# A change to a kernel

A Trainium2 kernel in raw Bass. Each change is traced through the code before it is run; then its result is given, and at the end why.

## The inputs

The reference program's inputs, by name, type and shape:

~~~text
L0_attn_x: float32 [4, 1024, 1024]
L0_attn_wq_w: float32 [1024, 1024]
L0_attn_wq_b: float32 [1024]
L0_attn_wk_w: float32 [1024, 256]
L0_attn_wk_b: float32 [256]
L0_attn_wv_w: float32 [1024, 256]
L0_attn_wv_b: float32 [256]
L0_attn_wo_w: float32 [1024, 1024]
L0_attn_wo_b: float32 [1024]
L0_ffn_router_w: float32 [4, 1024]
L0_ffn_A: float32 [4, 16, 1024]
L0_ffn_B: float32 [4, 1024, 16]
L0_c: float32 [4, 1024]
L0_wmod: float32 [1024, 6144]
~~~

## The kernel

This version passes the check below. Parts that the changes do not touch are left out, as marked.

~~~python
from contextlib import ExitStack
import concourse.bass as bass
from concourse import mybir
ALU = mybir.AluOpType
ACT = mybir.ActivationFunctionType
F32 = mybir.dt.float32
F32R = mybir.dt.float32r
BF16 = mybir.dt.bfloat16
AX_X = mybir.AxisListType.X
P = 128
EPS = 1e-5
GATE_FLOOR = 0.25
def is_int(i, value):
    return isinstance(i, int) and i == value
def adaln_block(nc, x, w_q, w_k, w_v, w_o, b_q, b_k, b_v, b_o, lora_in, lora_out, c_t, w_mod, ident_in, earlier_in, out):
    NTOK, D = x.shape
    NB = c_t.shape[2]
    S = NTOK // NB
    KT = D // P
    NKV = w_k.shape[1]
    HD = 32
    REP = D // NKV
    G = NKV // HD
# ... lines 24 to 29 left out
    NIT = NB * G
    q_hi_d = nc.dram_tensor("q_hi_d", (NIT, P, S), F32, kind="Internal").ap()
# ... lines 32 to 35 left out
    att_d = nc.dram_tensor("att_d", (NIT, P, S), F32, kind="Internal").ap()
# ... lines 37 to 48 left out
def project(nc, x, w_q, w_k, w_v, b_q, b_k, b_v, c_t, w_mod, ident_in, ident,
            q_hi_d, q_lo_d, k_hi_d, k_lo_d, v_d, mod_raw_d, mod_gate_d):
    NTOK, D = x.shape
    NB = c_t.shape[2]
    KT = D // P
    NKV = w_k.shape[1]
    KVT = NKV // P
    HD = 32
    G = NKV // HD
    NW = D + 2 * NKV
    BLK = 512
    HALF = 256
# ... lines 61 to 64 left out
    SLOTS = 4
# ... lines 66 to 93 left out
    with ExitStack() as ctx:
        def sb(name, shape, dt):
            return ctx.enter_context(nc.sbuf_tensor(name, shape, dt))
        def sem(name):
            return ctx.enter_context(nc.semaphore(name))
# ... lines 99 to 126 left out
        t_ps = ctx.enter_context(nc.psum_tensor("t_ps", [P, 2, 512], F32))
        o_ps = ctx.enter_context(nc.psum_tensor("o_ps", [P, OBANKS, 512], F32))
        m_ps = ctx.enter_context(nc.psum_tensor("m_ps", [P, 512], F32))
# ... lines 130 to 158 left out
        with nc.Block() as block:
# ... lines 160 to 235 left out
            def _(act):
# ... lines 237 to 239 left out
                def weights():
                    for ch in range(W_CHUNKS):
                        slot, kt = ch % SLOTS, ch // 2
# ... lines 243 to 247 left out
                def do(i, b, par, evs, vec):
                    for ev in evs:
                        if ev[0] == "stats":
                            half = i * 2 + (2 + ev[1])
                            act.wait_ge(stats_done, half + 1)
                            nc.scalar.activation(std[:, :], mv[:, :, 1], ACT.Sqrt, bias=eps[:, 0:1])\
                              .then_inc(std_done, 1)
                        elif ev[0] == "turn":
                            hf, kt = ev[1:]
                            tile = i * (2 * KT) + ((2 + hf) * KT + kt)
                            if kt == 0 and hf == 0 and not is_int(i, -1):
                                act.wait_ge(o_ready, i * NG)
                            act.wait_ge(h_ready, tile + 1)
                            nc.scalar.copy(h_hi[:, 1 - par, kt, hf * HALF:(hf + 1) * HALF], h_f[:, kt % 2, :])\
                              .then_inc(h_hi_done, 1)
                        elif ev[0] == "group" and ev[1] < QK:
                            g = ev[1]
                            act.wait_ge(o_taken, i * NG + (g + 1))
                            act.wait_ge(qk_out[g % 2], i * (32 * QK // 2) + 32 * (g // 2))
                            nc.scalar.copy(o_hi[:, g % 2, :], o_f[:, g % 2, :]).then_inc(o_hi_done, 1)
# ... lines 268 to 271 left out
            def _(pool):
                def weights():
                    for ch in range(W_CHUNKS):
                        slot, kt = ch % SLOTS, ch // 2
# ... lines 276 to 279 left out
                def do(i, b, par, evs, vec):
                    for ev in evs:
                        if ev[0] == "turn":
                            hf, kt = ev[1:]
                            tile = i * (2 * KT) + ((2 + hf) * KT + kt)
                            cols = slice(hf * HALF, (hf + 1) * HALF)
                            pool.wait_ge(h_hi_done, tile + 1)
                            nc.gpsimd.tensor_tensor(h_lo[:, 1 - par, kt, cols], h_f[:, kt % 2, :],
                                                    h_hi[:, 1 - par, kt, cols].bitcast(F32), ALU.subtract)\
                              .then_inc(h_lo_done, 1)
                        elif ev[0] == "group" and ev[1] < QK:
                            g = ev[1]
                            pool.wait_ge(o_hi_done, i * QK + (g + 1))
                            nc.gpsimd.tensor_tensor(o_lo[:, g % 2, :], o_f[:, g % 2, :],
                                                    o_hi[:, g % 2, :].bitcast(F32), ALU.subtract)\
                              .then_inc(o_lo_done, 1)
# ... lines 296 to 299 left out
            def _(dve):
                nc.vector.memset(eps[:, :], EPS)
                dve.wait_ge(c_exp, 1)
                nc.vector.tensor_scalar(cr[:, :, :], ce[:, :, :], 1.0, None, ALU.add).then_inc(c_step, 1)
                dve.wait_ge(c_step, 1)
                nc.vector.reciprocal(ce[:, :, :], cr[:, :, :]).then_inc(c_step, 1)
                dve.wait_ge(c_step, 2)
                nc.vector.tensor_tensor(cr[:, :, :], cs[:, :, :], ce[:, :, :], ALU.mult).then_inc(c_step, 1)
                dve.wait_ge(c_step, 3)
                nc.vector.tensor_copy(c_rep[:, :, :].rearrange("p k (b r) -> p k b r", b=NB),
                                      cr[:, :, :].unsqueeze(3).broadcast_to([P, KT, NB, 8])).then_inc(c_done, 1)
                def do(i, b, par, evs, vec):
                    for ev in evs:
                        if ev[0] == "stats":
                            half = i * 2 + (2 + ev[1])
                            dve.wait_ge(x_in, half * 16 + 16)
                            for t in range(HT):
                                for c in range(2):
                                    last = nc.vector.bn_stats(stats[:, t, c, :], xn[:, t, c * 512:(c + 1) * 512])
                            last.then_inc(ln_step, 1)
                            dve.wait_ge(ln_step, half * 2 + 1)
                            dve.sem_inc(waited, 1)
                            for t in range(HT):
                                last = nc.vector.bn_aggr(mv[:, t, :], stats[:, t, :, :].rearrange("p c s -> p (c s)"))
                            last.then_inc(stats_done, 1)
                        elif ev[0] == "norm":
                            half = i * 2 + (2 + ev[1])
                            dve.wait_ge(std_done, half + 1)
                            nc.vector.reciprocal(rstd[:, :], std[:, :]).then_inc(ln_step, 1)
                            dve.wait_ge(ln_step, half * 2 + 2)
                            for t in range(HT):
                                last = nc.vector.tensor_scalar(xn[:, t, :], xn[:, t, :], mv[:, t, 0:1],
                                                               rstd[:, t:t + 1], ALU.subtract, ALU.mult)
                            last.then_inc(xn_ready, 1)
                        elif ev[0] == "turn":
# ... lines 335 to 346 left out
                            at = b + par
                            nc.vector.tensor_scalar(h_f[:, kt % 2, :], t_ps[:, kt % 2, 0:HALF],
                                                    scale1[:, kt, bass.ds(at, 1)], shift[:, kt, bass.ds(at, 1)],
                                                    ALU.mult, ALU.add).then_inc(h_ready, 1)
                        elif ev[0] == "group":
                            g = ev[1]
                            dve.wait_ge(o_ready, i * NG + (g + 1))
                            bank = (par * NG + g) % OBANKS
                            if g < QK:
                                if not (is_int(i, 0) and g < 2):
                                    dve.wait_ge(o_lo_done, i * QK + (g - 1))
                                nc.vector.tensor_scalar(o_f[:, g % 2, :], o_ps[:, bank, :], bias_qk[:, g:g + 1],
                                                        None, ALU.add).then_inc(o_taken, 1)
                            else:
                                v = g - QK
                                dve.wait_ge(v_out[v % 2], i * (16 * VG // 2) + 16 * (v // 2))
                                nc.vector.tensor_tensor(v_f[:, v % 2, :], o_ps[:, bank, 0:NKV], bias_v[:, :],
                                                        ALU.add).then_inc(o_taken, 1)
                        elif ev == ("mod", 1):
# ... lines 366 to 373 left out
                            nc.vector.scalar_tensor_tensor(mmax[:, :], mrow[:, :], 0.0, mmax[:, :], ALU.is_ge, ALU.mult)
                            nc.vector.scalar_tensor_tensor(mmin[:, :], mrow[:, :], 0.0, mmin[:, :], ALU.is_lt, ALU.mult)\
                              .then_inc(row_step, 1)
                            dve.wait_ge(row_step, vec * 3 + 3)
                            nc.vector.tensor_tensor(mgate[:, :], mmax[:, :], mmin[:, :], ALU.add).then_inc(row_ready, 1)
# ... lines 379 to 381 left out
            def _(pe):
                pe.wait_ge(c_done, 1)
                for ch in range(MOD_CHUNKS):
                    pe.wait_ge(stage_in[ch % SLOTS], 16 * (ch // SLOTS + 1))
                    w = stage[:, ch % SLOTS, :].rearrange("p (k n) -> p k n", k=KT)
                    for kt in range(KT):
                        last = nc.tensor.matmul(m_ps[:, ch * NB:(ch + 1) * NB], w[:, kt, :], cr[:, kt, :],
                                                start=(kt == 0), stop=(kt == KT - 1))
                    last.then_inc(stage_used, 1)
                def do(i, b, par, evs, vec):
                    for ev in evs:
                        if ev[0] == "turn":
# ... lines 394 to 397 left out
                            if not (is_int(i, -1) and hf == 0 and kt < 2):
                                pe.wait_ge(h_ready, tile - 1)
                            for t in range(HT):
                                last = nc.tensor.transpose(t_ps[:, kt % 2, t * P:(t + 1) * P],
                                                           xn[:, t, kt * P:(kt + 1) * P], ident[:, :])
                            last.then_inc(turned, 1)
                        elif ev[0] == "group":
# ... lines 405 to 407 left out
                            if not (is_int(i, 0) and g < OBANKS):
                                pe.wait_ge(o_taken, i * NG + (g - OBANKS + 1))
                            bank = (par * NG + g) % OBANKS
                            for kt in range(KT):
                                for n, (h, w) in enumerate(((h_hi, w_hi), (h_hi, w_lo), (h_lo, w_hi))):
                                    begin, end = kt == 0 and n == 0, kt == KT - 1 and n == 2
                                    if g < QK:
                                        last = nc.tensor.matmul(o_ps[:, bank, :], w[:, kt, g * P:(g + 1) * P],
                                                                h[:, par, kt, :], start=begin, stop=end)
                                    else:
                                        v = g - QK
                                        last = nc.tensor.matmul(o_ps[:, bank, 0:NKV],
                                                                h[:, par, kt, v * P:(v + 1) * P],
                                                                w[:, kt, D + NKV:NW], start=begin, stop=end)
                            last.then_inc(o_ready, 1)
                        elif ev[0] == "mod":
                            part = ev[1]
                            if part == 0 and not (is_int(vec, 0)):
                                pe.wait_ge(row_ready, vec)
                            for s in range(SLOTS):
                                pe.wait_ge(stage_in[s], vec * 32 + (stage_base[s] + 16 * (part + 1)))
                                for j in range(4):
                                    last = nc.tensor.matmul(m_ps[32 * j:32 * j + 32, 0:HALF],
                                                            c_rep[:, part * SLOTS + s, :],
                                                            stage[:, s, j * HALF:(j + 1) * HALF],
                                                            start=(part == 0 and s == 0),
                                                            stop=(part == 1 and s == SLOTS - 1))
                                last.then_inc(stage_used, 1)
                stage_base = [16 * MOD_CHUNKS // SLOTS + sum(16 if ch % 2 == 0 else 32 for ch in range(W_CHUNKS)
                                                             if ch % SLOTS == s) for s in range(SLOTS)]
                do(-1, -1, 1, FIRST, None)
                pe.wait_ge(w_lo_done, W_CHUNKS)
                blocks(pe, do)
def attend(nc, w_o, ident, wo_hi, wo_lo, q_hi_d, q_lo_d, k_hi_d, k_lo_d, v_d, att_d):
    NIT, _, S = q_hi_d.shape
    HD = 32
    REP = P // HD
    KT = w_o.shape[0] // P
    D = w_o.shape[1]
# ... lines 447 to 479 stand in the diff
        def ps(name, shape):
# ... lines 481 to 498 stand in the diff
        a_sb = sb("a_sb", [P, 2, QW], F32)
        wo_st = sb("wo_st", [P, D], F32)
        st_ps = ps("st_ps", [P, 2, QW])
# ... lines 502 to 508 stand in the diff
        wo_lo_done = sem("wo_lo_done")
        consts = sem("consts")
        s_ready = sem("s_ready")
        max_done = sem("max_done")
        m_step = sem("m_step")
        m_made = sem("m_made")
        m_ready = sem("m_ready")
# ... lines 516 to 522 stand in the diff
        den_taken = sem("den_taken")
# ... lines 524 to 578 stand in the diff
                nc.gpsimd.memset(m_parts[:, :, :, :], 0.0)
                nc.gpsimd.tensor_copy(ident_b[:, :], ident[:, :]).then_inc(consts, 1)
                def split(n):
                    if not is_int(n, 0):
                        pool.wait_ge(wo_lo_done, n)
                    pool.dma_start(wo_st[:, :], w_o[bass.ds(n * P, P), :]).then_inc(wo_in, 16)
                    pool.wait_ge(wo_in, n * 16 + 16)
                    hi = wo_hi[:, bass.ds(n, 1), :].rearrange("p k n -> p (k n)")
                    lo = wo_lo[:, bass.ds(n, 1), :].rearrange("p k n -> p (k n)")
                    nc.gpsimd.tensor_copy(hi, wo_st[:, :]).then_inc(wo_hi_done, 1)
                    pool.wait_ge(wo_hi_done, n + 1)
                    nc.gpsimd.tensor_tensor(lo, wo_st[:, :], hi.bitcast(F32), ALU.subtract).then_inc(wo_lo_done, 1)
# ... lines 591 to 667 stand in the diff
                    dve.wait_ge(m_step, base + 3)
# ... lines 669 to 794 stand in the diff
    NB = mod_raw_d.shape[1]
    G = att_d.shape[0] // NB
    E = 4
    ER = lora_out.shape[0]
    R = ER // E
    LORA_SCALE = 4.0
    NT = NTOK // P
    TPB = NT // NB
    HW = 512
    XR = 8
    with ExitStack() as ctx:
        def sb(name, shape, dt):
            return ctx.enter_context(nc.sbuf_tensor(name, shape, dt))
        def ps(name, shape):
            return ctx.enter_context(nc.psum_tensor(name, shape, F32))
        def sem(name):
            return ctx.enter_context(nc.semaphore(name))
        ga = sb("ga", [P, NB, D], F32)
        up = sb("up", [ER, NB, D], F32)
# ... lines 814 to 821 left out
        ones = sb("ones2", [P, P], F32R)
# ... lines 823 to 842 left out
        total = sb("total", [P, 1], F32)
# ... lines 844 to 880 left out
        def slots(eng, do):
            for t in range(TPB):
                do(t, 0, t)
            with eng.Fori(1, NB) as b:
# ... lines 885 to 889 left out
        def tile_of(slot, b, t, lag):
            if isinstance(slot, int) and not 0 <= slot - lag < NT:
# ... lines 892 to 895 left out
        with nc.Block() as block:
            @block.sync
            def _(sp):
# ... lines 899 to 909 left out
                def do(slot, b, t):
                    now = tile_of(slot, b, t, 0)
                    if now:
                        T, b, t = now
                        u = t % 2
                        if not (is_int(T, 0) or is_int(T, 1)):
                            sp.wait_ge(a_lo_done, T - 1)
                        src = att_d.rearrange("i p s -> (i p) s")[bass.ds(b * (G * P), G * P), t * P:(t + 1) * P]
                        sp.dma_start(a_f[:, u, :, :], src.rearrange("(k p) s -> p k s", p=P)).then_inc(a_in[u], 16)
                        if not (isinstance(T, int) and T < 4):
                            sp.wait_ge(x1_ready, T - 3)
                        sp.dma_start(x_sb[:, t % 4, :], x[bass.ds(T * P, P), :]).then_inc(x_in[t % 4], 16)
                def both(slot, b, t):
                    do(slot, b, t)
                    old = tile_of(slot, b, t, LAG)
                    if old:
                        T, _, t = old
                        sp.wait_ge(y_ready, T * 2 + 2)
                        sp.dma_start(out[bass.ds(T * P, P), :], x1[:, t % XR, :]).then_inc(y_out[t % XR], 16)
# ... lines 929 to 933 left out
                def do(slot, b, t):
                    now = tile_of(slot, b, t, 0)
                    if now:
                        T, b, t = now
                        u = t % 2
                        pool.wait_ge(a_hi_done, T + 1)
                        nc.gpsimd.tensor_tensor(a_lo[:, u, :, :], a_f[:, u, :, :], a_hi[:, u, :, :].bitcast(F32),
                                                ALU.subtract).then_inc(a_lo_done, 1)
                slots(pool, do)
            @block.scalar
            def _(act):
                def do(slot, b, t):
                    now = tile_of(slot, b, t, 0)
                    if now:
                        T, _, tt = now
                        u = tt % 2
                        act.wait_ge(a_in[u], (T - u) * 8 + 16)
                        if not (is_int(T, 0) or is_int(T, 1)):
                            act.wait_ge(o_ready, T * 2 - 2)
                        nc.scalar.copy(a_hi[:, u, :, :], a_f[:, u, :, :]).then_inc(a_hi_done, 1)
                    now = tile_of(slot, b, t, 2)
                    if now:
                        act.wait_ge(var_done, now[0] + 1)
                        nc.scalar.activation(std[:, :], mv[:, 1:2], ACT.Sqrt, bias=eps[:, 0:1]).then_inc(std_done, 1)
                    now = tile_of(slot, b, t, 3)
                    if now:
                        act.wait_ge(low_ready, now[0] + 1)
                        nc.scalar.activation(ex[:, :], low[:, :], ACT.Exp).then_inc(ex_done, 1)
                    now = tile_of(slot, b, t, 2)
                    if now:
                        T, bb, tt = now
                        act.wait_ge(prep, 3)
                        act.wait_ge(turned, T + 1)
                        for kt in range(KT):
                            last = nc.scalar.activation(h_t[:, tt % 2, kt, :], t_ps[:, kt * P:(kt + 1) * P],
                                                        ACT.Identity, bias=batch(shift2, bb)[:, kt:kt + 1],
                                                        scale=batch(scale2, bb)[:, kt:kt + 1])
                        last.then_inc(h_ready, 1)
                    now = tile_of(slot, b, t, 3)
                    if now:
                        T, _, tt = now
                        act.wait_ge(gmid_turned, T + 1)
                        nc.scalar.copy(gmid_t[:, tt % 2, :], g_ps[0:ER, MID_T]).then_inc(gmid_taken, 1)
# ... lines 977 to 980 left out
            def _(dve):
# ... lines 982 to 996 left out
                def do(slot, b, t):
                    now = tile_of(slot, b, t, 2)
                    if now:
# ... lines 1000 to 1009 left out
                        for c in range(2):
                            last = nc.vector.bn_stats(stats[:, c, :], xs[:, c * HW:(c + 1) * HW])
# ... lines 1012 to 1061 left out
                def add(now, half):
                    T, _, tt = now
                    cols = slice(half * HW, (half + 1) * HW)
                    dve.wait_ge(d_ready, T * 2 + (half + 1))
                    nc.vector.tensor_tensor(x1[:, tt % XR, cols], d_ps[:, :], x1[:, tt % XR, cols], ALU.add)\
                      .then_inc(y_ready, 1)
# ... lines 1068 to 1168 left out
~~~

## The check

Each version is built for the chip and then run in the instruction-level simulator with its race detector on. The run must end, and the outputs must be finite and agree with the reference within bounds. A version can fail by a data race, a semaphore race, a deadlock, NaN or inf, wrong values, a read of memory that it has not written, or a refusal by the build. The simulator fills memory that was never written with NaN and refuses most reads of bytes that still belong to an earlier tile.

## Change 1, to the kernel above

~~~diff
--- before.py
+++ after.py
@@ -447,33 +447,48 @@
     SCALE = float(HD) ** -0.5
     QW = 512
     NQW = S // QW
+    HEADS = REP // NQW
+    NPAIR = NIT * REP // HEADS
     NKT = S // P
-    STEPS = NQW * NKT
+    STEPS = NKT
     TILES = STEPS * REP
     STACK = 3 * HD
     ROWS = STACK + 3
-    PT = NKT
+    QR = 4
     SUMMED = 6
     SUMS = SUMMED - 1
+    RAWS = NKT - SUMMED
     LATE_DEN = 3
     DIVIDE = 4
+    PIECES = 4
     LATE = 3
     ring = []
-    for j in range(REP):
+    for jj in range(HEADS):
         for t in range(NKT):
-            if j and t == LATE:
-                ring.append(("m", j - 1))
-            ring.append(("s", j, t))
-    ring.append(("m", REP - 1))
+            if t == LATE:
+                ring.append(("m", jj - 1))
+            ring.append(("s", jj, t))
     NRING = len(ring)
-    PLAN = {s: [] for s in range(STEPS)}
-    per_step = [3, 3, 2, 3, 3, 2, 3, 3, 3, 2, 2, 3, 3]
-    at = 0
-    for s, n in enumerate(per_step):
-        PLAN[s + 2] = list(range(at, at + n))
+    NS = HEADS * NKT
+    assert NRING % 2 == 0
+    AHEAD = 7
+    order = [(1, e) for e in range(AHEAD, NRING)] + [(2, e) for e in range(AHEAD)]
+    per_step = [2, 2, 3, 2, 2, 2, 3, 2]
+    PLAN, at = [], 0
+    for n in per_step:
+        PLAN.append(order[at:at + n])
         at += n
-    assert at == NRING - 1
-    PLAN[STEPS - 1] = [NRING - 1]
+    assert at == NRING
+    def exists(pair, e):
+        if isinstance(pair, int):
+            if ring[e] == ("m", -1):
+                return 1 <= pair <= NPAIR
+            return pair < NPAIR
+        return True
+    def s_index(e):
+        return sum(x[0] == "s" for x in ring[:e + 1])
+    def below(i, value):
+        return isinstance(i, int) and i < value
     with ExitStack() as ctx:
         def sb(name, shape, dt):
             return ctx.enter_context(nc.sbuf_tensor(name, shape, dt))
@@ -481,18 +496,18 @@
             return ctx.enter_context(nc.psum_tensor(name, shape, F32))
         def sem(name):
             return ctx.enter_context(nc.semaphore(name))
-        q_st = sb("q_st", [ROWS, 2, REP, S], F32R)
+        q_st = sb("q_st", [ROWS, QR, HEADS, S], F32R)
         k_st = sb("k_st", [ROWS, 2, S], F32R)
         v_sb = sb("v_sb", [P, 2, NKT, HD], F32)
-        p_t = sb("p_t", [P, PT, REP, QW], F32)
+        p_t = sb("p_t", [P, NKT, REP, QW], F32)
+        p_sum = sb("p_sum", [P, 2, REP, QW], F32)
         ones = sb("ones", [P, HD], F32)
         ident_b = sb("ident_b", [P, P], BF16)
-        mx = sb("mx", [P, 2, NKT], F32)
+        mx = sb("mx", [P, HEADS, NKT], F32)
         rest1 = sb("rest1", [P, NKT], F32)
         rest2 = sb("rest2", [P, NKT], F32)
-        m_parts = sb("m_parts", [P, 2, NKT, P], BF16)
+        m_parts = sb("m_parts", [P, HEADS, NKT, P], BF16)
         num_sb = sb("num_sb", [P, QW], F32)
-        p_sum = sb("p_sum", [P, 2, REP, QW], F32)
         den_t = sb("den_t", [P, QW // 32, 32], F32)
         rden_c = sb("rden_c", [P, QW // 32], F32)
         rden = sb("rden", [P, QW], F32)
@@ -502,7 +517,8 @@
         s_ps = ps("s_ps", [P, 2, S])
         num_ps = ps("num_ps", [P, QW])
         den_ps = ps("den_ps", [P, QW])
-        qk_in = [sem(f"qk_in{u}") for u in range(2)]
+        q_in = [sem(f"q_in{u}") for u in range(QR)]
+        k_in = [sem(f"k_in{u}") for u in range(2)]
         v_in = [sem(f"v_in{u}") for u in range(2)]
         wo_in = sem("wo_in")
         wo_hi_done = sem("wo_hi_done")
@@ -516,7 +532,8 @@
         m_put = sem("m_put")
         st_ready = sem("st_ready")
         exp_done = sem("exp_done")
-        pv_done = sem("pv_done")
+        num_done = sem("num_done")
+        den_done = sem("den_done")
         sum_done = sem("sum_done")
         sum_used = sem("sum_used")
         num_taken = sem("num_taken")
@@ -524,55 +541,64 @@
         rden_step = sem("rden_step")
         a_ready = sem("a_ready")
         a_out = [sem(f"a_out{u}") for u in range(2)]
-        def iterations(eng, do):
-            do(0, 0, True, True)
-            do(1, 1, False, True)
-            with eng.Fori(1, NIT // 2 - 1) as n:
-                do(n * 2, 0, False, True)
-                do(n * 2 + 1, 1, False, True)
-            do(NIT - 2, 0, False, True)
-            do(NIT - 1, 1, False, False)
-        def s_count(r):
-            return sum(e[0] == "s" for e in ring[:r])
-        def m_count(r):
-            return sum(e[0] == "m" for e in ring[:r])
-        NS, NM = s_count(NRING), m_count(NRING)
+        def pairs(eng, do):
+            for pair in range(QR):
+                do(pair, pair, pair // 2)
+            with eng.Fori(1, NPAIR // QR - 1) as n:
+                for slot in range(QR):
+                    do(n * QR + slot, slot, n * 2 + slot // 2)
+            for pair in range(NPAIR - QR, NPAIR):
+                do(pair, pair % QR, pair // 2)
+        def start(do):
+            for e in range(NRING):
+                do(0, 0, e)
+            for e in range(AHEAD):
+                do(1, 1, e)
         with nc.Block() as block:
             @block.sync
             def _(sp):
-                def load_qk(it, u):
+                def load_q(pair, slot):
                     for row, src in ((0, q_hi_d), (1, q_lo_d), (2, q_hi_d)):
-                        sp.dma_start(q_st[row * HD:(row + 1) * HD, u, :, :].bitcast(F32),
-                                     src.rearrange("i (j d) s -> (i j) d s", d=HD)[bass.ds(it * REP, REP)]
-                                     .rearrange("j d s -> d j s")).then_inc(qk_in[u], 16)
+                        sp.dma_start(q_st[row * HD:(row + 1) * HD, slot, :, :].bitcast(F32),
+                                     src.rearrange("i (j d) s -> (i j) d s", d=HD)[bass.ds(pair * HEADS, HEADS)]
+                                     .rearrange("j d s -> d j s")).then_inc(q_in[slot], 16)
+                def load_k(it, u):
                     for row, src in ((0, k_hi_d), (1, k_hi_d), (2, k_lo_d)):
                         sp.dma_start(k_st[row * HD:(row + 1) * HD, u, :].bitcast(F32), src[bass.ds(it * HD, HD), :])\
-                          .then_inc(qk_in[u], 16)
+                          .then_inc(k_in[u], 16)
                 def load_v(it, u):
                     sp.dma_start(v_sb[:, u, :, :], v_d.rearrange("i p t c -> (i p) t c")[bass.ds(it * P, P)])\
                       .then_inc(v_in[u], 16)
-                def store(half, par, it):
-                    sp.wait_ge(a_ready, half + 1)
-                    sp.dma_start(att_d.rearrange("i p s -> (i p) s")[bass.ds(it * P, P), par * QW:(par + 1) * QW],
-                                 a_sb[:, par, :]).then_inc(a_out[par], 16)
-                load_qk(0, 0)
+                def store(pair, slot):
+                    par = slot % 2
+                    sp.wait_ge(a_ready, pair + 1)
+                    for h in range(NQW):
+                        sp.dma_start(att_d.rearrange("i p s -> (i p) s")[bass.ds(pair * (HEADS * HD), HEADS * HD),
+                                                                         h * QW:(h + 1) * QW],
+                                     a_sb[h * HEADS * HD:(h + 1) * HEADS * HD, par, :]).then_inc(a_out[par], 16)
+                load_k(0, 0)
+                load_q(0, 0)
+                load_q(1, 1)
                 load_v(0, 0)
-                load_qk(1, 1)
-                def do(it, u, first, more):
-                    if not first:
-                        store(it * 2 - 1, 1, it - 1)
-                    if more:
-                        if not first:
-                            sp.wait_ge(pv_done, it * STEPS)
+                load_q(2, 2)
+                def do(pair, slot, it):
+                    u = slot // 2
+                    if not below(pair, 1):
+                        sp.wait_ge(st_ready, pair * TILES)
+                    if slot % 2 == 0 and not is_int(it, NIT - 1):
+                        load_k(it + 1, 1 - u)
+                    if below(pair, NPAIR - QR + 1) or not isinstance(pair, int):
+                        load_q(pair + (QR - 1), (slot + QR - 1) % QR)
+                    if not below(pair, 1):
+                        store(pair - 1, (slot - 1) % QR)
+                    if slot % 2 == 1 and not is_int(it, NIT - 1):
+                        if not below(pair, 2):
+                            sp.wait_ge(num_done, (pair - 1) * STEPS)
                         load_v(it + 1, 1 - u)
-                    store(it * 2, 0, it)
-                    if more and not is_int(it, NIT - 2):
-                        sp.wait_ge(st_ready, it * TILES + TILES)
-                        load_qk(it + 2, u)
-                iterations(sp, do)
-                store(2 * NIT - 1, 1, NIT - 1)
+                pairs(sp, do)
+                store(NPAIR - 1, QR - 1)
                 for u in range(2):
-                    sp.wait_ge(a_out[u], 16 * NIT)
+                    sp.wait_ge(a_out[u], 16 * NQW * NPAIR // 2)
             @block.gpsimd
             def _(pool):
                 nc.gpsimd.memset(ones[:, :], 1.0)
@@ -591,77 +617,77 @@
                 split(0)
                 with pool.Fori(1, KT) as n:
                     split(n)
-                def do(it, u, first, more):
-                    for h in range(NQW):
-                        half = it * 2 + h
-                        total = p_sum[:, h, :, :]
-                        for kt in range(1, SUMMED):
-                            pool.wait_ge(exp_done, it * TILES + ((h * NKT + kt) * REP + REP))
-                            if kt == 1:
-                                if not first:
-                                    pool.wait_ge(sum_used, half - 1)
-                                before = p_t[:, 0, :, :]
-                            else:
-                                pool.wait_ge(sum_done, half * SUMS + (kt - 1))
-                                before = total
-                            nc.gpsimd.tensor_tensor(total, before, p_t[:, kt, :, :], ALU.add).then_inc(sum_done, 1)
-                iterations(pool, do)
+                def do(pair, slot, it):
+                    total = p_sum[:, slot % 2, :, :]
+                    for kt in range(1, SUMMED):
+                        pool.wait_ge(exp_done, pair * TILES + (kt * REP + REP))
+                        if kt == 1:
+                            if not below(pair, 2):
+                                pool.wait_ge(sum_used, pair - 1)
+                            before = p_t[:, 0, :, :]
+                        else:
+                            pool.wait_ge(sum_done, pair * SUMS + (kt - 1))
+                            before = total
+                        nc.gpsimd.tensor_tensor(total, before, p_t[:, kt, :, :], ALU.add).then_inc(sum_done, 1)
+                pairs(pool, do)
             @block.scalar
             def _(act):
-                def put(it, u, r):
-                    j = ring[r][1]
-                    if j == 0 and not is_int(it, 0) and not is_int(it, 1):
-                        act.wait_ge(st_ready, it * TILES - TILES)
-                    act.wait_ge(m_ready, it * NM + (j + 1))
-                    nc.scalar.copy(q_st[STACK:ROWS, u, j, :], s_ps[STACK:ROWS, r % 2, :]).then_inc(m_put, 1)
-                for r in range(NRING):
-                    if ring[r][0] == "m":
-                        put(0, 0, r)
-                def take_num(half):
-                    act.wait_ge(pv_done, half * NKT + NKT)
-                    if not is_int(half, 0):
-                        act.wait_ge(a_ready, half)
+                def put(pair, slot, e):
+                    if ring[e][0] != "m" or not exists(pair, e):
+                        return
+                    jj = ring[e][1]
+                    if jj < 0:
+                        pair, slot, jj = pair - 1, (slot - 1) % QR, HEADS - 1
+                    if not below(pair, QR):
+                        act.wait_ge(st_ready, (pair - (QR - 1)) * TILES)
+                    act.wait_ge(m_ready, pair * HEADS + (jj + 1))
+                    nc.scalar.copy(q_st[STACK:ROWS, slot, jj, :], s_ps[STACK:ROWS, e % 2, :]).then_inc(m_put, 1)
+                start(put)
+                def take_num(pair):
+                    act.wait_ge(num_done, pair * STEPS + STEPS)
+                    if not below(pair, 1):
+                        act.wait_ge(a_ready, pair)
                     nc.scalar.copy(num_sb[:, :], num_ps[:, :]).then_inc(num_taken, 1)
-                def do(it, u, first, more):
+                def do(pair, slot, it):
                     for s in range(STEPS):
-                        if s % NKT == 1 and not (first and s == 1):
-                            take_num(it * 2 + (s // NKT - 1))
-                        if not (first and s < PT):
-                            act.wait_ge(pv_done, it * STEPS + (s - PT + 1))
-                            if s % NKT < SUMMED:
-                                act.wait_ge(sum_done, it * (2 * SUMS) + ((s // NKT - 1) * SUMS + max(s % NKT, 1)))
-                        for j in range(REP):
-                            tile = it * TILES + (s * REP + j)
-                            act.wait_ge(st_ready, tile + 1)
-                            nc.scalar.activation(p_t[:, s % PT, j, :], st_ps[:, j % 2, :], ACT.Exp, scale=SCALE)\
+                        if s == 1 and not below(pair, 1):
+                            take_num(pair - 1)
+                        if not below(pair, 1):
+                            act.wait_ge(num_done, (pair - 1) * STEPS + (s + 1))
+                            if s < SUMMED:
+                                act.wait_ge(sum_done, (pair - 1) * SUMS + max(s, 1))
+                            else:
+                                act.wait_ge(den_done, (pair - 1) * RAWS + (s - SUMMED + 1))
+                        for c in range(REP):
+                            act.wait_ge(st_ready, pair * TILES + (s * REP + c + 1))
+                            nc.scalar.activation(p_t[:, s, c, :], st_ps[:, c % 2, :], ACT.Exp, scale=SCALE)\
                               .then_inc(exp_done, 1)
-                        if more:
-                            for r in PLAN[s]:
-                                if ring[r][0] == "m":
-                                    put(it + 1, 1 - u, r)
-                iterations(act, do)
-                take_num(2 * NIT - 1)
+                        for ahead, e in PLAN[s]:
+                            put(pair + ahead, (slot + ahead) % QR, e)
+                pairs(act, do)
+                take_num(NPAIR - 1)
             @block.vector
             def _(dve):
                 nc.vector.memset(k_st[STACK:ROWS, :, :].bitcast(F32), 1.0).then_inc(consts, 1)
                 dve.wait_ge(consts, 2)
-                def entry(it, u, r):
-                    if ring[r][0] != "s":
+                def entry(pair, slot, e):
+                    if ring[e][0] != "s" or not exists(pair, e):
                         return
-                    j, t = ring[r][1:]
-                    dve.wait_ge(s_ready, it * NS + (j * NKT + t + 1))
-                    nc.vector.tensor_reduce(mx[:, j % 2, t:t + 1], s_ps[:, r % 2, :], AX_X, ALU.max)\
+                    jj, t = ring[e][1:]
+                    done = jj * NKT + t + 1
+                    dve.wait_ge(s_ready, pair * NS + done)
+                    nc.vector.tensor_reduce(mx[:, jj, t:t + 1], s_ps[:, e % 2, :], AX_X, ALU.max)\
                       .then_inc(max_done, 1)
                     if t < NKT - 1:
                         return
-                    dve.wait_ge(max_done, it * NS + (j * NKT + t + 1))
-                    if not (is_int(it, 0) and j < 2):
-                        dve.wait_ge(m_ready, it * NM + (j - 1))
-                    part = [m_parts[:, j % 2, :, STACK + n] for n in range(3)]
-                    base = it * (4 * REP) + 4 * j
-                    nc.vector.tensor_scalar(part[0], mx[:, j % 2, :], -1.0, None, ALU.mult).then_inc(m_step, 1)
+                    dve.wait_ge(max_done, pair * NS + done)
+                    if not below(pair, 1):
+                        dve.wait_ge(m_ready, (pair - 1) * HEADS + (jj + 1))
+                    part = [m_parts[:, jj, :, STACK + n] for n in range(3)]
+                    base = pair * (4 * HEADS) + 4 * jj
+                    nc.vector.tensor_scalar(part[0], mx[:, jj, :], -1.0, None, ALU.mult).then_inc(m_step, 1)
                     dve.wait_ge(m_step, base + 1)
-                    nc.vector.scalar_tensor_tensor(rest1[:, :], mx[:, j % 2, :], -1.0, part[0], ALU.mult,
+                    nc.vector.scalar_tensor_tensor(rest1[:, :], mx[:, jj, :], -1.0, part[0], ALU.mult,
                                                    ALU.subtract).then_inc(m_step, 1)
                     dve.wait_ge(m_step, base + 2)
                     nc.vector.tensor_copy(part[1], rest1[:, :]).then_inc(m_step, 1)
@@ -669,126 +695,126 @@
                     nc.vector.tensor_tensor(rest2[:, :], rest1[:, :], part[1], ALU.subtract).then_inc(m_step, 1)
                     dve.wait_ge(m_step, base + 4)
                     nc.vector.tensor_copy(part[2], rest2[:, :]).then_inc(m_made, 1)
-                for r in range(NRING):
-                    entry(0, 0, r)
-                def divide(half, par):
-                    dve.wait_ge(sum_used, half + 1)
-                    nc.vector.transpose(den_t[:, :, :].rearrange("p c r -> p (c r)"), den_ps[:, :]).then_inc(den_taken, 1)
-                    dve.wait_ge(den_taken, half + 1)
-                    nc.vector.reciprocal(rden_c[:, :], den_t[:, :, 0]).then_inc(rden_step, 1)
-                    dve.wait_ge(rden_step, half * 2 + 1)
-                    nc.vector.transpose(rden[:, :], rden_c[:, :].unsqueeze(2).broadcast_to([P, QW // 32, 32]))\
-                      .then_inc(rden_step, 1)
-                    dve.wait_ge(rden_step, half * 2 + 2)
-                    dve.wait_ge(num_taken, half + 1)
-                    if not (is_int(half, 0) or is_int(half, 1)):
-                        dve.wait_ge(a_out[par], (half - par) * 8)
-                    nc.vector.tensor_tensor(a_sb[:, par, :], num_sb[:, :], rden[:, :], ALU.mult).then_inc(a_ready, 1)
-                def do(it, u, first, more):
+                start(entry)
+                def divide(pair, par, piece):
+                    if piece == 0:
+                        dve.wait_ge(sum_used, pair + 1)
+                        nc.vector.transpose(den_t[:, :, :].rearrange("p c r -> p (c r)"), den_ps[:, :])\
+                          .then_inc(den_taken, 1)
+                    elif piece == 1:
+                        dve.wait_ge(den_taken, pair + 1)
+                        nc.vector.reciprocal(rden_c[:, :], den_t[:, :, 0]).then_inc(rden_step, 1)
+                    elif piece == 2:
+                        dve.wait_ge(rden_step, pair * 2 + 1)
+                        nc.vector.transpose(rden[:, :], rden_c[:, :].unsqueeze(2).broadcast_to([P, QW // 32, 32]))\
+                          .then_inc(rden_step, 1)
+                    else:
+                        dve.wait_ge(rden_step, pair * 2 + 2)
+                        dve.wait_ge(num_taken, pair + 1)
+                        if not below(pair, 2):
+                            dve.wait_ge(a_out[par], (pair - par) * (8 * NQW))
+                        nc.vector.tensor_tensor(a_sb[:, par, :], num_sb[:, :], rden[:, :], ALU.mult)\
+                          .then_inc(a_ready, 1)
+                def do(pair, slot, it):
                     for s in range(STEPS):
-                        if s % NKT == DIVIDE and not (first and s == DIVIDE):
-                            divide(it * 2 + (s // NKT - 1), (s // NKT - 1) % 2)
-                        if more:
-                            for r in PLAN[s]:
-                                entry(it + 1, 1 - u, r)
-                iterations(dve, do)
-                divide(2 * NIT - 1, 1)
+                        if s >= DIVIDE and not below(pair, 1):
+                            divide(pair - 1, (slot - 1) % 2, s - DIVIDE)
+                        for ahead, e in PLAN[s]:
+                            entry(pair + ahead, (slot + ahead) % QR, e)
+                pairs(dve, do)
+                for piece in range(PIECES):
+                    divide(NPAIR - 1, (NPAIR - 1) % 2, piece)
             @block.tensor
             def _(pe):
                 pe.wait_ge(consts, 2)
-                def entry(it, u, r):
-                    if r >= 2:
-                        before = r - 2
-                        kind, s_n, m_n = ring[before][0], s_count(before) + 1, m_count(before) + 1
-                        if kind == "s":
-                            pe.wait_ge(max_done, it * NS + s_n)
-                        else:
-                            pe.wait_ge(m_put, it * NM + m_n)
-                    elif not is_int(it, 0):
-                        if r == 0:
-                            pe.wait_ge(max_done, it * NS)
-                        else:
-                            pe.wait_ge(m_put, it * NM)
-                    if ring[r][0] == "s":
-                        j, t = ring[r][1:]
-                        if r == 0:
-                            pe.wait_ge(qk_in[u], (it - u) * 48 + 96)
+                def entry(pair, slot, e):
+                    if not exists(pair, e):
+                        return
+                    if e < 2:
+                        if not below(pair, 1):
+                            pe.wait_ge(max_done, (pair - 1) * NS + s_index(NRING - 2 + e))
+                    elif ring[e - 2][0] == "s" or not exists(pair, e - 2):
+                        pe.wait_ge(max_done, pair * NS + s_index(e - 2))
+                    else:
+                        pe.wait_ge(m_put, pair * HEADS + (ring[e - 2][1] + 1))
+                    if ring[e][0] == "s":
+                        jj, t = ring[e][1:]
+                        if e == 0:
+                            pe.wait_ge(q_in[slot], (pair - slot) * (48 // QR) + 48)
+                            if slot % 2 == 0:
+                                pe.wait_ge(k_in[slot // 2], (pair - slot) * (48 // QR) + 48)
                         for n in range(NQW):
-                            last = nc.tensor.matmul(s_ps[:, r % 2, n * QW:(n + 1) * QW],
-                                                    q_st[0:STACK, u, j, t * P:(t + 1) * P],
-                                                    k_st[0:STACK, u, n * QW:(n + 1) * QW], start=True, stop=True)
+                            last = nc.tensor.matmul(s_ps[:, e % 2, n * QW:(n + 1) * QW],
+                                                    q_st[0:STACK, slot, jj, t * P:(t + 1) * P],
+                                                    k_st[0:STACK, slot // 2, n * QW:(n + 1) * QW],
+                                                    start=True, stop=True)
                         last.then_inc(s_ready, 1)
                     else:
-                        j = ring[r][1]
-                        pe.wait_ge(m_made, it * NM + (j + 1))
+                        jj = ring[e][1]
+                        pe.wait_ge(m_made, pair * HEADS + (jj + 1))
                         for t in range(NKT):
-                            last = nc.tensor.matmul(s_ps[:, r % 2, t * P:(t + 1) * P], m_parts[:, j % 2, t, :],
-                                                    ident_b[:, :], start=True, stop=True)
+                            last = nc.tensor.matmul(s_ps[:, e % 2, t * P:(t + 1) * P],
+                                                    m_parts[:, jj % HEADS, t, :], ident_b[:, :], start=True, stop=True)
                         last.then_inc(m_ready, 1)
-                for r in range(NRING):
-                    entry(0, 0, r)
-                def scores(it, u, s, j):
-                    tile = it * TILES + (s * REP + j)
-                    if not (is_int(it, 0) and s == 0 and j < 2):
-                        pe.wait_ge(exp_done, tile - 1)
+                start(entry)
+                def scores(pair, slot, s, c):
+                    h, jj = c // HEADS, c % HEADS
+                    if not (below(pair, 1) and s == 0 and c < 2):
+                        pe.wait_ge(exp_done, pair * TILES + (s * REP + c - 1))
+                    if s == 0 and h == 0:
+                        pe.wait_ge(m_put, pair * HEADS + (jj + 1))
+                    nc.tensor.matmul(st_ps[:, c % 2, :], k_st[:, slot // 2, s * P:(s + 1) * P],
+                                     q_st[:, slot, jj, h * QW:(h + 1) * QW], start=True, stop=True)\
+                      .then_inc(st_ready, 1)
+                def add_num(pair, slot, s):
+                    pe.wait_ge(exp_done, pair * TILES + (s * REP + REP))
                     if s == 0:
-                        pe.wait_ge(m_put, it * NM + (j + 1))
-                    half, kt = s // NKT, s % NKT
-                    nc.tensor.matmul(st_ps[:, j % 2, :], k_st[:, u, kt * P:(kt + 1) * P],
-                                     q_st[:, u, j, half * QW:(half + 1) * QW], start=True, stop=True)\
-                      .then_inc(st_ready, 1)
-                def add(it, u, s, which):
-                    kt = s % NKT
-                    half = it * 2 + s // NKT
-                    raw = kt >= SUMMED
-                    if which == "num":
-                        pe.wait_ge(exp_done, it * TILES + (s * REP + REP))
-                        if s == 0:
-                            pe.wait_ge(v_in[u], (it - u) * 8 + 16)
-                        if kt == 0 and not is_int(half, 0):
-                            pe.wait_ge(num_taken, half)
-                        for j in range(REP):
-                            last = nc.tensor.matmul(num_ps[j * HD:(j + 1) * HD, :], v_sb[:, u, kt, :],
-                                                    p_t[:, s % PT, j, :], start=kt == 0, stop=kt == NKT - 1)
-                        if not raw:
-                            last.then_inc(pv_done, 1)
-                    elif raw:
-                        if kt == SUMMED and not is_int(half, 0):
-                            pe.wait_ge(den_taken, half)
-                        for j in range(REP):
-                            last = nc.tensor.matmul(den_ps[j * HD:(j + 1) * HD, :], ones[:, :],
-                                                    p_t[:, s % PT, j, :], start=kt == SUMMED, stop=False)
-                        last.then_inc(pv_done, 1)
-                def add_sum(half, par):
-                    pe.wait_ge(sum_done, half * SUMS + SUMS)
-                    for j in range(REP):
-                        last = nc.tensor.matmul(den_ps[j * HD:(j + 1) * HD, :], ones[:, :], p_sum[:, par, j, :],
+                        if slot % 2 == 0:
+                            pe.wait_ge(v_in[slot // 2], (pair - slot) * (16 // QR) + 16)
+                        if not below(pair, 1):
+                            pe.wait_ge(num_taken, pair)
+                    for c in range(REP):
+                        last = nc.tensor.matmul(num_ps[c * HD:(c + 1) * HD, :], v_sb[:, slot // 2, s, :],
+                                                p_t[:, s, c, :], start=s == 0, stop=s == NKT - 1)
+                    last.then_inc(num_done, 1)
+                def add_den(pair, s):
+                    if s == SUMMED and not below(pair, 1):
+                        pe.wait_ge(den_taken, pair)
+                    for c in range(REP):
+                        last = nc.tensor.matmul(den_ps[c * HD:(c + 1) * HD, :], ones[:, :], p_t[:, s, c, :],
+                                                start=s == SUMMED, stop=False)
+                    last.then_inc(den_done, 1)
+                def add_sum(pair, par):
+                    pe.wait_ge(sum_done, pair * SUMS + SUMS)
+                    for c in range(REP):
+                        last = nc.tensor.matmul(den_ps[c * HD:(c + 1) * HD, :], ones[:, :], p_sum[:, par, c, :],
                                                 start=False, stop=True)
                     last.then_inc(sum_used, 1)
-                def do(it, u, first, more):
+                def do(pair, slot, it):
                     for s in range(STEPS):
-                        plan = PLAN[s] if more else []
-                        prev = (it, u, s - 1) if s else (it - 1, 1 - u, STEPS - 1)
-                        scores(it, u, s, 0)
-                        scores(it, u, s, 1)
-                        for r in plan[:1]:
-                            entry(it + 1, 1 - u, r)
-                        if not (first and s == 0):
-                            add(*prev, "num")
-                        scores(it, u, s, 2)
-                        scores(it, u, s, 3)
-                        for r in plan[1:2]:
-                            entry(it + 1, 1 - u, r)
-                        if not (first and s == 0):
-                            add(*prev, "den")
-                        if s % NKT == LATE_DEN and not (first and s == LATE_DEN):
-                            add_sum(it * 2 + (s // NKT - 1), (s // NKT - 1) % 2)
-                        for r in plan[2:]:
-                            entry(it + 1, 1 - u, r)
-                iterations(pe, do)
-                add(NIT - 1, 1, STEPS - 1, "num")
-                add(NIT - 1, 1, STEPS - 1, "den")
-                add_sum(2 * NIT - 1, 1)
+                        plan = PLAN[s]
+                        before = (pair, slot, s - 1) if s else (pair - 1, (slot - 1) % QR, STEPS - 1)
+                        is_first = below(pair, 1) and s == 0
+                        scores(pair, slot, s, 0)
+                        for ahead, e in plan[:1]:
+                            entry(pair + ahead, (slot + ahead) % QR, e)
+                        scores(pair, slot, s, 1)
+                        if not is_first:
+                            add_num(*before)
+                        scores(pair, slot, s, 2)
+                        for ahead, e in plan[1:2]:
+                            entry(pair + ahead, (slot + ahead) % QR, e)
+                        scores(pair, slot, s, 3)
+                        if not is_first and before[2] >= SUMMED:
+                            add_den(before[0], before[2])
+                        if s == LATE_DEN and not below(pair, 1):
+                            add_sum(pair - 1, (slot - 1) % 2)
+                        for ahead, e in plan[2:]:
+                            entry(pair + ahead, (slot + ahead) % QR, e)
+                pairs(pe, do)
+                add_num(NPAIR - 1, QR - 1, STEPS - 1)
+                add_den(NPAIR - 1, STEPS - 1)
+                add_sum(NPAIR - 1, 1)
 def finish(nc, x, b_o, lora_in, lora_out, earlier_in, ident, wo_hi, wo_lo, att_d, mod_raw_d, mod_gate_d, out):
     NTOK, D = x.shape
     KT = D // P
~~~

### Trace

1. Hunks in order.
   - Constants: `HEADS`, `NPAIR`, `STEPS`, `ring`, `AHEAD`, `PLAN`, `exists`, `s_index`, `below`.
   - Buffers: `q_st`, `mx`, `m_parts`, `p_t`, `p_sum`.
   - Semaphores: `q_in`, `k_in`, `num_done`, `den_done` replace `qk_in`, `pv_done`.
   - Drivers: `pairs` and `start`.
   - sync: `load_q`, `load_k`, `load_v`, `store`.
   - gpsimd: partial sums into `p_sum`.
   - scalar: `put`, `take_num`, exp into `p_t`.
   - vector: `entry`, and `divide` in four pieces.
   - tensor: `entry` on `s_ps`, `scores` on `st_ps`, `add_num`, `add_den`, `add_sum`.

2. Sizes. The old plan filled keys 2 to 14 and then `PLAN[STEPS - 1]`, with 35 = NRING - 1 entries. That fits STEPS = 16, NKT = 8, S = 1024, REP = 4, NQW = 2. Now HEADS = 2, NPAIR = 2·NIT, STEPS = 8, TILES = 32, RAWS = 2, NS = 16.
   - `q_st` per partition: 4·2·1024·4 = 32 KiB, as 2·4·1024·4 was. `mx` and `m_parts` keep a middle size of 2, `p_t` keeps 8, and `p_sum` only moves. There is no space growth.
   - PSUM: `s_ps` has 4 banks, `st_ps` 2, `num_ps` 1 and `den_ps` 1, which makes the 8 banks the Trainium skill (PSUM) gives.

3. Ring by hand. Index 0-2: s(0,0..2). Index 3: ("m", -1). Index 4-8: s(0,3..7). Index 9-11: s(1,0..2). Index 12: ("m", 0). Index 13-17: s(1,3..7). NRING = 18 is even, so slot `e % 2` keeps its parity across pairs.
   - `order` is (1,7)..(1,17), eleven entries, then (2,0)..(2,6). `per_step` sums to 18.
   - Steps 0-4 take 2+2+3+2+2 = 11. Step 5 takes (2,0),(2,1). Step 6 takes (2,2),(2,3),(2,4). Step 7 takes (2,5),(2,6).

4. sync loads. Can `load_q(pair + 3)` overwrite rows still read? Its slot is that of pair - 1, and `sp.wait_ge(st_ready, pair * TILES)` covers all of that pair's scores; its ring entries precede them on the PE queue. The third q load into slot 2 is issued at the start, and pair 0 loads slot 3.
   - `q_in[slot]` rises by 48 per use. The wait is 12·(pair - slot) + 48: 48 for pair 0, 96 for pair 4. Only the full count is waited for.
   - `k_in[1]` for pair 2 needs 48, and pair 6 needs 96; `load_k(it + 1)` runs at even slots behind the same `st_ready` wait. `v_in` for pair 4 needs 32, and its load waits on `num_done` for all pairs through pair - 2. These close on those lines.

5. `p_t`, sums and stores. The exp of pair 1, step 6 waits `den_done` 0·2 + 1 and `num_done` 7, so both readers of that slice are done. Below step 6 it waits `sum_done`, with step 0 waiting for the first sum.
   - `den_ps` restarts at s = 6 behind `den_taken`; `num_ps` restarts behind `num_taken`. `a_out` gains 32 per store, and `(pair - par) * 16` gives 32 for pair 2. `a_sb` row group h·64 matches c = h·2 + jj. Closed.

6. PE ring entries in the prologue. For pair 0, e = 3, `exists` gives `1 <= 0`, false, so nothing is issued. Then e = 5 finds `not exists(pair, e - 2)` and waits `max_done` ≥ s_index(3) = 3. Entries 0, 1, 2 supply that. For pair 1, e = 3, the wait is max_done ≥ 16 + s_index(1) = 18; entries (1,0) and (1,1) supply 17 and 18. Then `m_made` ≥ 1·2 + 0 = 2 comes from pair 0's e = 8 and e = 17. `put` turns this into pair 0, jj = 1 and waits `m_ready` ≥ 2. The prologue runs.

7. A middle trip. Pair 4, step 6 issues (6,3). It waits max_done ≥ 6·16 + 2 = 98. DVE reduced (6,0) and (6,1) at step 5, bringing the count to 98 after all 96 of pairs 0-5. Those pairs are complete because step 4 ended (5,17). This holds.
   - `scores(5, .., 0, 1)` waits m_put ≥ 12, which that m entry feeds. Closed.

8. The last trips. Does the same wait hold when pair + 2 = NPAIR? Take `pair = NPAIR - 2` in the unrolled tail.
   - Step 5: (NPAIR, 0) and (NPAIR, 1) have `return pair < NPAIR` false, so neither PE nor DVE issues anything. Step 6, (NPAIR, 2): likewise nothing.
   - Step 6, (NPAIR, 3): `if ring[e] == ("m", -1): return 1 <= pair <= NPAIR` is true. This is the transposition of the negated maxima of pair NPAIR - 1, head 1, and it is needed.
   - In PE `entry`, e = 3 is not below 2. The next line is `elif ring[e - 2][0] == "s" or not exists(pair, e - 2):`. `ring[1]` is an s, so the PE runs `pe.wait_ge(max_done, pair * NS + s_index(e - 2))`, which is NPAIR·16 + 2.

9. Who can raise `max_done` that far? The printed increment is the `tensor_reduce` in DVE `entry`, once per existing s entry. Pairs 0 to NPAIR - 1 each give 16: pair 0 gets all 18 entries from `start`, pair 1 gets e = 0..6 there and 7..17 from pair 0's steps 0-4, and later pairs follow the plan. The final total is NPAIR·16. The two missing increments would be those of (NPAIR, 0) and (NPAIR, 1), which `exists` removes. The semaphore stays two short on every schedule. The `not exists` arm picks the same formula, so it does not lower the value.

10. Consequence. The PE stops in that wait, so the m matmul, `m_ready` for pair NPAIR - 1 head 1, and the later `scores` never issue. ACT's `put` for that entry waits `m_ready` ≥ NPAIR·2 and blocks, while sync waits for `st_ready` of the last pairs. The Trainium skill's hang page names exactly an unsatisfiable set of semaphore waits as a cause.

11. Anything earlier? `divide` puts its pieces at steps 4 to 7 with `den_taken`, `rden_step` and `num_taken` waits between them; `add_sum` at PE step 3 precedes piece 0. The m_parts rewrite waits for `m_ready` of the same head one pair before: (pair - 1)·2 + jj + 1. New operands are of the same kinds and engines as the old ones, and `den_done` comes from the den matmuls themselves. No race or refusal is found before the tail.

12. Weighing. The one fault found is the tail wait of step 8, certain on every schedule and independent of timing. Steps 4 to 7 leave nothing that should trip the detector before it. The forecast is a hang at pair NPAIR - 2, step 6, with the PE waiting for `max_done` to reach a value two above its final total.

Verdict before the run: it deadlocks (chance of passing: 3 in 100).

### Result

The version deadlocked.

~~~text
DeadlockException: Deadlock detected!
simulate(): machine quiescent with 9 timeline(s) still parked — deadlock:
  The program has branches, so an instruction said to be still to come may never run.
  Core 0: PE is stuck at I-10161 (EventSemaphore, just before kernel.py:756): max_done (Sem145) is 1024 and must be >= 1026. Everything found on this core that adds to it has run; DVE I-7513 (TensorReduce, kernel.py:679) is the last in program order.
  Core 0: DVE is stuck at I-7534 (StreamTranspose, kernel.py:702): sum_used (Sem155) is 62 and must be >= 63. PE I-10253 (Matmult, kernel.py:790) would add 1, but comes 64 instructions after I-10161, where PE is stuck; 1 more instruction would add to it.
  Core 0: SP is stuck at I-4694 (EventSemaphore, just before kernel.py:576): st_ready (Sem150) is 2011 and must be >= 2016. PE I-10171 (Matmult, kernel.py:766) would add 1, but comes 9 instructions after I-10161, where PE is stuck; 36 more instructions would add to it.
  Core 0: ACT is stuck at I-6418 (Activation, kernel.py:663): st_ready (Sem150) is 2011 and must be >= 2012. PE I-10171 (Matmult, kernel.py:766) would add 1, but comes 9 instructions after I-10161, where PE is stuck; 36 more instructions would add to it.
  Core 0: PL is stuck at I-5014 (EventSemaphore, just before kernel.py:631): exp_done (Sem151) is 2011 and must be >= 202
~~~

## Trying a fix

Steps 8 and 9 found this fault: the PE's `max_done` wait wants 1026, which is 64·16 + 2, while 1024 is the final total. The repair must wait instead for slot 1's last real use, entry (63, 17), so for `pair * NS`.

~~~diff
--- before.py
+++ after.py
@@ -734,4 +734,6 @@
                         if not below(pair, 1):
                             pe.wait_ge(max_done, (pair - 1) * NS + s_index(NRING - 2 + e))
+                    elif ring[e - 2][0] == "s" and not exists(pair, e - 2):
+                        pe.wait_ge(max_done, pair * NS)
                     elif ring[e - 2][0] == "s" or not exists(pair, e - 2):
                         pe.wait_ge(max_done, pair * NS + s_index(e - 2))
~~~

Only (NPAIR, 3) takes the new arm, and all 1024 reductions supply its count. They include the read of `s_ps` slot 1 by (63, 17), so the rewrite stays ordered. Pair 0's e = 5 keeps its old wait. The remaining counts close: `m_made` 128, `m_ready` 128, `m_put` 128 and `a_out` 1024. The risk left is a fault in the last two pairs or in the handover to `finish`, which the hang hid; it looks small. Chance of passing: 94 in 100.

The patched version passed the check.

The run confirms that the added arm ends the hang and that nothing in the last two pairs or in `finish` failed behind it; the patched version was not run on a chip. The patch cures the fault and gives up no overlap: the DVE raises `m_made` to the value this entry needs only after its own wait for all reductions. The arm could therefore also have skipped the `max_done` wait, so "The repair must wait instead for slot 1's last real use" is too strong: the `m_made` wait already orders the rewrite after that read.

## Why change 1 failed

The rule comes from the code: a wait must not exceed the increments that run. Before the change, `plan = PLAN[s] if more else []` dropped every lookahead entry in the last iteration, and ("m", REP - 1) closed its own iteration's ring, so no entry was kept past the end. The same wait would stall a chip (not run); the Trainium skill lists unsatisfiable semaphore waits as a cause of hangs.

The trace in hindsight. The forecast was right, and by the real cause. Steps 8 and 9 decided it.

Step 10 is false in "ACT's `put` for that entry waits `m_ready` ≥ NPAIR·2 and blocks". ACT never reaches that `put`: it is stuck in the exp of pair 62, step 6, c = 3, at st_ready 2012 = 62·32 + 28, and the plan's puts follow the exps. Step 10's SP wait agrees with the message's 2016 = 63·32.

The patched version adds only one arm to the PE's `entry`, so what steps 4 to 7 and 11 closed raised no failure in the simulator.

To carry over. When a software-pipelined schedule drops the entries past the last trip but keeps one of them, recompute each wait of the kept entry from the entries that actually run, not from the dropped predecessors its formula names.
